# A change to a kernel

A Trainium2 kernel in Tile for eight cores. Each change is traced through the code before it is run; then its result is given, and at the end why.

## The inputs

From the reference program:

~~~python
kernel_name = 'mk_xattn_ffn_d1_seqx_r4_cef4a8'
~~~

The reference program's inputs, by name, type and shape, before any split over the cores:

~~~text
x: bfloat16 [16, 256, 512]
ctx_2048: bfloat16 [16, 256, 512]
L0_xattn_Wq: bfloat16 [256, 256]
L0_xattn_bq: bfloat16 [256]
L0_xattn_Wk: bfloat16 [256, 256]
L0_xattn_bk: bfloat16 [256]
L0_xattn_Wv: bfloat16 [256, 256]
L0_xattn_bv: bfloat16 [256]
L0_xattn_Wo: bfloat16 [256, 256]
L0_xattn_bo: bfloat16 [256]
L0_ffn_A: bfloat16 [8, 64, 512]
L0_ffn_B: bfloat16 [8, 512, 64]
L0_ffn_Wr: bfloat16 [8, 512]
L0_ffn_br: bfloat16 [8]
~~~

## The kernel

This version passes the check below.

~~~python
from concourse import bass, masks, mybir
from concourse.libnrt import ArmIdentity
from concourse.kernels.custom_comms.operand import get_peer_info
F32 = mybir.dt.float32
BF16 = mybir.dt.bfloat16
AF = mybir.ActivationFunctionType
ALU = mybir.AluOpType
ET = mybir.EngineType
N_ARMS = 512
SAFE_SCORE = 60.0
def input_shard_spec():
    sh = (("core_a", "core_b", "hbm"), None, None)
    return {"x": sh, "ctx_2048": sh}
def arm_routes():
    ids = [ArmIdentity(k, n=N_ARMS) for k in range(N_ARMS)]
    pa_of = {(a.node_id_4, a.logical): a.pa for a in ids}
    routes = {}
    for a in ids:
        base = a.logical - a.logical % 8
        dst = pa_of[(a.node_id_4, base)]
        peer = get_peer_info(a.pa, dst)
        counts = []
        for r in range(1, 8):
            counts.append(get_peer_info(pa_of[(a.node_id_4, base + r)], dst).peer_dma_mask.bit_count())
        routes[int(a)] = (a.logical % 8, peer, counts)
    return routes
def kernel(tc, ins, outs):
    nc = tc.nc
    x, ctx = ins["x"], ins["ctx_2048"]
    out = outs[0]
    out_v = out[:, :, :].rearrange("(r b) (c p) t -> b c p r t", b=2, p=128)
    routes = arm_routes()
    with (
        tc.sbuf_pool(name="const", bufs=1) as cp,
        tc.sbuf_pool(name="work", bufs=2) as wp,
        tc.sbuf_pool(name="pexp", bufs=6) as pp,
        tc.psum_pool(name="ps", bufs=1) as ps_all,
    ):
        recv = [[cp.tile([128, 8, 512], BF16, name=f"recv{b}{c}") for c in range(2)] for b in range(2)]
        x_sb = [cp.tile([128, 2, 512], BF16, name=f"x{b}") for b in range(2)]
        c_sb = [cp.tile([128, 2, 512], BF16, name=f"c{b}") for b in range(2)]
        w_n = {n: cp.tile([128, 2, 256], BF16, name=f"wn_{n}") for n in "qkvo"}
        a_n = cp.tile([128, 4, 512], BF16, name="a_n")
        b_n = cp.tile([128, 4, 8, 64], BF16, name="b_n")
        wr_n = cp.tile([8, 512], BF16, name="wr_n")
        rows = {n: cp.tile([1, 256], BF16, name=f"row_{n}") for n in "qkvo"}
        row_br = cp.tile([1, 8], BF16, name="row_br")
        def ld(eng, dst, src):
            eng.dma_start(out=dst, in_=src)
        def wsrc(n):
            return ins[f"L0_xattn_W{n}"][:, :].rearrange("(j p) c -> p j c", p=128)
        def csrc(t, b):
            return t[b, :, :].rearrange("(j p) t -> p j t", p=128)
        def row(n):
            return ins[f"L0_xattn_b{n}"][:].rearrange("(a c) -> a c", a=1)
        ld(nc.sync, x_sb[0][:, 0], csrc(x, 0)[:, 0])
        ld(nc.scalar, x_sb[0][:, 1], csrc(x, 0)[:, 1])
        ld(nc.sync, w_n["k"][:], wsrc("k"))
        ld(nc.scalar, w_n["q"][:], wsrc("q"))
        ld(nc.sync, c_sb[0][:], csrc(ctx, 0))
        ld(nc.sync, rows["k"][:], row("k"))
        ld(nc.sync, rows["q"][:], row("q"))
        ld(nc.sync, w_n["v"][:], wsrc("v"))
        ld(nc.sync, c_sb[1][:], csrc(ctx, 1))
        ld(nc.sync, x_sb[1][:], csrc(x, 1))
        ld(nc.sync, w_n["o"][:], wsrc("o"))
        for n in "vo":
            ld(nc.sync, rows[n][:], row(n))
        ld(nc.sync, a_n[:], ins["L0_ffn_A"][:, :, :].rearrange("e r d -> (e r) d").rearrange("(k p) d -> p k d", p=128))
        ld(nc.sync, wr_n[:], ins["L0_ffn_Wr"][:, :])
        ld(nc.sync, row_br[:], ins["L0_ffn_br"][:].rearrange("(a c) -> a c", a=1))
        bsrc = ins["L0_ffn_B"][:, :, :].rearrange("e (k p) r -> k p e r", p=128)
        for k in range(4):
            ld(nc.sync, b_n[:, k], bsrc[k])
        warm = cp.tile([128, 512], BF16, name="warm")
        nc.vector.memset(warm[:], 0.0)
        one_row = cp.tile([1, 128], BF16, name="one_row")
        nc.vector.memset(one_row[:], 1.0)
        neg_half = cp.tile([128, 2], F32, name="neg_half")
        nc.vector.memset(neg_half[:], -0.5)
        ident = cp.tile([128, 128], BF16, name="ident")
        masks.make_identity(nc, ident[:])
        head_mask = cp.tile([128, 8], F32, name="head_mask")
        nc.gpsimd.memset(head_mask[:], 1.0)
        nc.gpsimd.affine_select(out=head_mask[:], in_=head_mask[:], compare_op=ALU.is_ge, fill=0.0,
                                base=0, pattern=[[-16, 8]], channel_multiplier=1)
        nc.gpsimd.affine_select(out=head_mask[:], in_=head_mask[:], compare_op=ALU.is_ge, fill=0.0,
                                base=15, pattern=[[16, 8]], channel_multiplier=-1)
        iota8 = cp.tile([128, 8], F32, name="iota8")
        nc.gpsimd.iota(iota8[:], pattern=[[1, 8]], base=0, channel_multiplier=0, allow_small_or_imprecise_dtypes=True)
        wT = {n: cp.tile([128, 2, 256], BF16, name=f"wT_{n}") for n in "qkvo"}
        aT = cp.tile([128, 4, 512], BF16, name="aT")
        bT = cp.tile([128, 4, 512], BF16, name="bT")
        wrT = cp.tile([128, 4, 8], BF16, name="wrT")
        bias_all = cp.tile([128, 2, 2], F32, name="bias_all")
        bias_qk = {"k": bias_all[:, 0], "q": bias_all[:, 1]}
        bv_col = cp.tile([128, 2], BF16, name="bv_col")
        bo_col = cp.tile([128, 2], F32, name="bo_col")
        br_bc = cp.tile([128, 8], F32, name="br_bc")
        v_sb = [cp.tile([128, 4, 16, 17], BF16, name=f"v{b}") for b in range(2)]
        for b in range(2):
            nc.gpsimd.memset(v_sb[b][:, :, :, 16:17], 1.0)
        kz = [cp.tile([128, 8, 512], BF16, name=f"kz{b}") for b in range(2)]
        q_sb = [cp.tile([128, 2, 512], BF16, name=f"q{b}") for b in range(2)]
        k_sb = [cp.tile([128, 2, 512], BF16, name=f"k{b}") for b in range(2)]
        head_mask_b = cp.tile([128, 8], BF16, name="head_mask_b")
        nc.gpsimd.tensor_copy(head_mask_b[:], head_mask[:])
        pair_mask = cp.tile([128, 4], F32, name="pair_mask")
        nc.gpsimd.tensor_tensor(pair_mask[:], head_mask[:, 0:4], head_mask[:, 4:8], ALU.add)
        xn1 = [cp.tile([128, 2, 512], BF16, name=f"xn{b}") for b in range(2)]
        o_sb = [[cp.tile([128, 512], BF16, name=f"osb{b}{c}") for c in range(2)] for b in range(2)]
        attnT = [[cp.tile([128, 512], BF16, name=f"attnT{b}{g}") for g in range(2)] for b in range(2)]
        def bank(i, shape, dt=F32):
            key = "_".join(str(v) for v in shape)
            return ps_all.tile(shape, dt, name=f"bank{i}_{key}_{'f' if dt == F32 else 'b'}", offset=2048 * i)
        def m_ps(shape, dt=F32):
            return bank(7, shape, dt)
        def o_psum(shape, dt=F32):
            return bank(6, shape, dt)
        def dummy(ps, n):
            for _ in range(n):
                nc.tensor.matmul(ps, warm[:, 0:128], warm[:, 0:ps.shape[1]], start=True, stop=True)
        def prep_w(n, eng, bk=7):
            ps = bank(bk, [128, 2, 256], BF16)
            for cc in range(2):
                for oc in range(2):
                    nc.tensor.transpose(ps[:, cc, oc * 128:(oc + 1) * 128], w_n[n][:, oc, cc * 128:(cc + 1) * 128], ident[:])
            eng(wT[n][:], ps[:])
        def prep_bias(bk):
            ps = bank(bk, [128, 2, 2])
            for i, n in enumerate("kq"):
                for g in range(2):
                    nc.tensor.matmul(ps[:, i, g:g + 1], rows[n][:, g * 128:(g + 1) * 128], one_row[:, 0:1], start=True, stop=True)
            nc.scalar.copy(bias_all[:], ps[:])
        def prep_bo():
            ps = m_ps([128, 2])
            for g in range(2):
                sl = slice(g * 128, (g + 1) * 128)
                nc.tensor.matmul(ps[:, g:g + 1], rows["o"][:, sl], one_row[:, 0:1], start=True, stop=False)
                for cc in range(2):
                    nc.tensor.matmul(ps[:, g:g + 1], wT["o"][:, cc, sl], bv_col[:, cc:cc + 1], start=False, stop=cc == 1)
            nc.vector.tensor_copy(bo_col[:], ps[:])
        def prep_a(dc0):
            ps = m_ps([128, 2, 512], BF16)
            for i in range(2):
                for k in range(4):
                    nc.tensor.transpose(ps[:, i, k * 128:(k + 1) * 128], a_n[:, k, (dc0 + i) * 128:(dc0 + i + 1) * 128], ident[:])
            nc.vector.tensor_copy(aT[:, dc0:dc0 + 2], ps[:])
        def prep_b(ec0):
            ps = m_ps([128, 2, 512], BF16)
            for i in range(2):
                for k in range(4):
                    nc.tensor.transpose(ps[:, i, k * 128:(k + 1) * 128],
                                        b_n[:, k, 2 * (ec0 + i):2 * (ec0 + i) + 2, :].rearrange("p e r -> p (e r)"), ident[:])
            nc.vector.tensor_copy(bT[:, ec0:ec0 + 2], ps[:])
        def prep_small():
            ps = m_ps([128, 48])
            for g in range(2):
                nc.tensor.matmul(ps[:, g:g + 1], rows["v"][:, g * 128:(g + 1) * 128], one_row[:, 0:1], start=True, stop=True)
            nc.tensor.matmul(ps[:, 8:16], one_row[:], row_br[:], start=True, stop=True)
            for dc in range(4):
                nc.tensor.matmul(ps[:, 16 + 8 * dc:24 + 8 * dc], wr_n[:, dc * 128:(dc + 1) * 128], ident[0:8, 0:8], start=True, stop=True)
            nc.vector.tensor_copy(wrT[:], ps[:, 16:48].rearrange("p (c e) -> p c e", e=8))
            nc.vector.tensor_copy(br_bc[:], ps[:, 8:16])
            nc.vector.tensor_copy(bv_col[:], ps[:, 0:2])
        def rstd(mv, n):
            r = wp.tile([128, n], F32, name=f"rstd{n}")
            nc.vector.tensor_scalar(r[:], mv[:, :, 1], 1e-5, None, ALU.add)
            nc.gpsimd.tensor_tensor(r[:], r[:], neg_half[:, 0:n], ALU.pow)
            return r
        ln = {}
        def ln1_bn(b, j):
            if j == 0:
                ln[b] = (wp.tile([128, 2, 6], F32, name="ln_st2"), wp.tile([128, 2, 2], F32, name="ln_mv2"))
            nc.vector.bn_stats(ln[b][0][:, j], x_sb[b][:, j])
        def ln1_aggr(b):
            st6, mv = ln[b]
            for j in range(2):
                nc.vector.bn_aggr(mv[:, j], st6[:, j])
            ln[b] = (mv, rstd(mv, 2))
        def ln1_apply(b, js=(0, 1)):
            mv, r = ln[b]
            for j in js:
                nc.vector.tensor_scalar(xn1[b][:, j], x_sb[b][:, j], mv[:, j, 0:1], r[:, j:j + 1], ALU.subtract, ALU.mult)
        def proj_mm(n, b, g, ps, cc):
            src = c_sb[b] if n == "k" else xn1[b]
            nc.tensor.matmul(ps, wT[n][:, cc, g * 128:(g + 1) * 128], src[:, cc], start=cc == 0, stop=cc == 1)
        def proj(n, b, g):
            src = c_sb[b] if n == "k" else xn1[b]
            dst = (k_sb if n == "k" else q_sb)[b][:, g]
            ps = m_ps([128, 512])
            for cc in range(2):
                proj_mm(n, b, g, ps[:], cc)
            nc.vector.tensor_scalar(dst, ps[:], bias_qk[n][:, g:g + 1], None, ALU.add)
        def mk_kz(b, g, js, eng):
            for j in js:
                eng.tensor_scalar(kz[b][:, 4 * g + j], k_sb[b][:, g], pair_mask[:, j:j + 1], 0.0, ALU.mult, ALU.add)
        def proj_v(b, ss, bk=7):
            n = len(ss)
            ps = bank(bk, [128, n, 256])
            for i, s in enumerate(ss):
                for cc in range(2):
                    nc.tensor.matmul(ps[:, i], c_sb[b][:, cc, s * 128:(s + 1) * 128], wT["v"][:, cc], start=cc == 0, stop=cc == 1)
            for i, s in enumerate(ss):
                nc.vector.tensor_copy(v_sb[b][:, s, :, 0:16], ps[:, i].rearrange("p (h k) -> p h k", k=16))
        tiles = [(b, g, j, c) for b in range(2) for g in range(2) for j in range(4) for c in range(4)]
        st = {}
        def emit_qk(i):
            b, g, j, c = tiles[i]
            ps = bank(2 * (i % 3), [128, 2, 512])
            for half in range(2):
                rows_ = slice(64 * half, 64 * half + 64)
                nc.tensor.matmul(ps[:, half], kz[b][rows_, 4 * g + j, c * 128:(c + 1) * 128], q_sb[b][rows_, g], start=True, stop=True)
            return ps
        def emit_exp(ps):
            pt = pp.tile([128, 2, 512], BF16, name="p_exp")
            nc.scalar.activation(pt[:], ps[:], AF.Exp, scale=0.25)
            return pt
        def emit_pv(i, pt):
            b, g, j, c = tiles[i]
            jl = j % 2
            if jl == 0 and c == 0:
                st["o"] = o_psum([128, 4, 2, 2, 17])
            o_ps = st["o"]
            for half in range(2):
                for t in range(4):
                    nc.tensor.matmul(o_ps[:, t, jl, half], pt[:, half, t * 128:(t + 1) * 128], v_sb[b][:, c, 8 * g + 4 * half + j],
                                     start=(jl == 0 and c == 0 and half == 0 and t == 0),
                                     stop=(jl == 1 and c == 3 and half == 1 and t == 3), skip_group_check=True)
            if c == 3:
                if j == 0:
                    st["an"] = st["an", b, g] = wp.tile([128, 4, 2, 4, 16], BF16, name="attn_n")
                if i == len(tiles) - 5:
                    divide(st["an"], o_ps, j, [0])
                elif i == len(tiles) - 1:
                    divide(st["an"], o_ps, j - 1, [1])
                elif i == 31:
                    later.append(lambda: divide(st["an"], o_ps, j - 1, [0, 1]))
                elif jl == 1:
                    src = wp.tile([128, 4, 2, 2, 17], F32, name="o_raw")
                    nc.vector.tensor_copy(src[:], o_ps[:])
                    an = st["an"]
                    later.append(lambda: divide(an, src, j - 1, [0, 1], nc.gpsimd))
        later = []
        def divide(an, src, j0, jls, eng=nc.vector):
            n = len(jls)
            rd = wp.tile([128, 4, n, 2], F32, name=f"rden{n}")
            nc.vector.reciprocal(rd[:], src[:, :, jls[0]:jls[0] + n, :, 16])
            for jl in jls:
                eng.tensor_tensor(an[:, :, :, j0 + jl], src[:, :, jl, :, 0:16],
                                        rd[:, :, jl - jls[0]].unsqueeze(3).to_broadcast([128, 4, 2, 16]), ALU.mult)
        def attn_T(ps, ts, an):
            for k, t in enumerate(ts):
                nc.tensor.transpose(ps[:, k * 128:(k + 1) * 128], an[:, t].rearrange("p a h k -> p (a h k)"), ident[:])
        def attn_T_job(b, g):
            ps = m_ps([128, 512], BF16)
            attn_T(ps, range(4), st["an", b, g])
            nc.vector.tensor_copy(attnT[b][g][:], ps[:])
        sq = [cp.tile([128, 4, 512], BF16, name=f"sq{b}") for b in range(2)]
        nrm = [cp.tile([128, 2], BF16, name=f"nrm{b}") for b in range(2)]
        safe = [cp.tile([1, 1], mybir.dt.int32, name=f"safe{b}") for b in range(2)]
        safe_reg = {}
        def squares(b):
            for g in range(2):
                nc.gpsimd.tensor_tensor(sq[b][:, g], k_sb[b][:, g], k_sb[b][:, g], ALU.mult)
                nc.gpsimd.tensor_tensor(sq[b][:, 2 + g], q_sb[b][:, g], q_sb[b][:, g], ALU.mult)
        def norms(b):
            ps = m_ps([128, 2, 2, 4, 8])
            for i in range(4):
                for t in range(4):
                    nc.tensor.matmul(ps[:, i // 2, i % 2, t], sq[b][:, i, t * 128:(t + 1) * 128], head_mask_b[:], start=True, stop=True)
            nc.vector.tensor_reduce(nrm[b][:], ps[:].rearrange("p i g t h -> p i (g t h)"), mybir.AxisListType.X, ALU.max)
        def bound(b):
            ps = m_ps([1, 2, 128])
            for i in range(2):
                nc.tensor.matmul(ps[:, i], nrm[b][:, i:i + 1], ident[:], start=True, stop=True)
            top = wp.tile([1, 2], F32, name="top")
            nc.vector.tensor_reduce(top[:], ps[:], mybir.AxisListType.X, ALU.max)
            prod = wp.tile([1, 1], F32, name="prod")
            nc.vector.tensor_tensor(prod[:], top[:, 0:1], top[:, 1:2], ALU.mult)
            nc.vector.tensor_scalar(safe[b][:], prod[:], 16.0 * SAFE_SCORE * SAFE_SCORE, None, ALU.is_le)
        def load_safe(b):
            safe_reg[b] = nc.values_load(safe[b][0:1, 0:1], min_val=0, max_val=1,
                                         skip_runtime_bounds_check_because="a comparison writes only 0 or 1")
        def redo_attention(b):
            with tc.If(safe_reg[b] == 0):
                for g in range(2):
                    an = wp.tile([128, 4, 8, 16], BF16, name="an_safe")
                    with tc.For_i(0, 8, 1) as h, tc.For_i(0, 4, 1) as t:
                        kh = wp.tile([128, 512], BF16, name="kh_safe")
                        nc.vector.tensor_scalar(kh[:], k_sb[b][:, g], head_mask[:, bass.ds(h, 1)], None, ALU.mult)
                        ps = m_ps([128, 512])
                        nc.tensor.matmul(ps[:], q_sb[b][:, g, bass.ds(t * 128, 128)], kh[:], start=True, stop=True)
                        sc = wp.tile([128, 512], F32, name="sc_safe")
                        nc.vector.tensor_copy(sc[:], ps[:])
                        mx = wp.tile([128, 1], F32, name="mx_safe")
                        nc.vector.tensor_reduce(mx[:], sc[:], mybir.AxisListType.X, ALU.max)
                        nc.vector.tensor_scalar(mx[:], mx[:], -0.25, None, ALU.mult)
                        p = wp.tile([128, 512], BF16, name="p_safe")
                        nc.scalar.activation(p[:], sc[:], AF.Exp, bias=mx[:], scale=0.25)
                        pst = m_ps([128, 512], BF16)
                        for c in range(4):
                            nc.tensor.transpose(pst[:, c * 128:(c + 1) * 128], p[:, c * 128:(c + 1) * 128], ident[:])
                        pT = wp.tile([128, 512], BF16, name="pT_safe")
                        nc.vector.tensor_copy(pT[:], pst[:])
                        po = m_ps([128, 17])
                        for c in range(4):
                            nc.tensor.matmul(po[:], pT[:, c * 128:(c + 1) * 128], v_sb[b][:, c, bass.ds(h + 8 * g, 1), :].rearrange("p a k -> p (a k)"),
                                             start=c == 0, stop=c == 3)
                        rd = wp.tile([128, 1], F32, name="rd_safe")
                        nc.vector.reciprocal(rd[:], po[:, 16:17])
                        nc.vector.tensor_scalar(an[:, bass.ds(t, 1), bass.ds(h, 1), :].rearrange("p a b k -> p (a b k)"), po[:, 0:16], rd[:], None, ALU.mult)
                    ps = m_ps([128, 512], BF16)
                    for c in range(4):
                        nc.tensor.transpose(ps[:, c * 128:(c + 1) * 128], an[:, c].rearrange("p h k -> p (h k)"), ident[:])
                    nc.vector.tensor_copy(attnT[b][g][:], ps[:])
        T = [[dict() for _ in range(2)] for _ in range(2)]
        def wo_mm(b, oc, g, ps, start):
            nc.tensor.matmul(ps, wT["o"][:, g, oc * 128:(oc + 1) * 128], attnT[b][g][:], start=start, stop=g == 1)
        def ln2_stats(d, src):
            st6 = wp.tile([128, 1, 6], F32, name="ln_st1")
            mv = wp.tile([128, 1, 2], F32, name="ln_mv1")
            nc.vector.bn_stats(st6[:, 0], src)
            nc.vector.bn_aggr(mv[:, 0], st6[:, 0])
            d["mv"] = mv
        def xc_T(d, ps, dcs):
            for k, dc in enumerate(dcs):
                nc.tensor.transpose(ps[:, k * 128:(k + 1) * 128], d["xc"][:, dc * 128:(dc + 1) * 128], ident[:])
            if "xT" not in d:
                d["xT"] = wp.tile([128, 512], BF16, name="xT")
        def logits(d, ps):
            logits_mm(d, ps)
            logits_evac(d, ps)
            argmax(d)
        def logits_mm(d, ps):
            for dc in range(4):
                nc.tensor.matmul(ps, d["xT"][:, dc * 128:(dc + 1) * 128], wrT[:, dc], start=dc == 0, stop=dc == 3)
        def logits_evac(d, ps):
            d["lg"] = wp.tile([128, 8], F32, name="lg")
            nc.vector.scalar_tensor_tensor(d["lg"][:], ps, d["r"][:], br_bc[:], ALU.mult, ALU.add)
        def argmax(d):
            lg = d["lg"]
            mx = wp.tile([128, 8], F32, name="mx")
            nc.vector.max(mx[:], lg[:])
            ix = wp.tile([128, 8], mybir.dt.uint32, name="ix")
            nc.vector.max_index(ix[:], mx[:], lg[:])
            d["oh"] = wp.tile([128, 8], F32, name="oh")
            nc.vector.tensor_scalar(d["oh"][:], iota8[:], ix[:, 0:1], None, ALU.is_equal)
            nmx = wp.tile([128, 1], F32, name="nmx")
            nc.vector.tensor_scalar(nmx[:], mx[:, 0:1], -1.0, None, ALU.mult)
            d["nmx"] = nmx
        def weight(d):
            ex = wp.tile([128, 8], F32, name="ex")
            sm = wp.tile([128, 1], F32, name="sm")
            nc.scalar.activation(ex[:], d["lg"][:], AF.Exp, bias=d["nmx"][:], accum_out=sm[:])
            d["sm"] = sm
        def weight2(d):
            w = wp.tile([128, 1], F32, name="wgt")
            nc.vector.reciprocal(w[:], d["sm"][:])
            nc.vector.tensor_scalar(w[:], w[:], d["r"][:], 1.0 / 64.0, ALU.mult, ALU.mult)
            d["w"] = w
        def a_mm(d, ps, half, dcs):
            for dc in dcs:
                nc.tensor.matmul(ps, d["xT"][:, dc * 128:(dc + 1) * 128], aT[:, dc, 256 * half:256 * half + 256],
                                 start=dc == 0, stop=dc == 3)
        def mask_h(d, ps, half):
            if "hm" not in d:
                d["hm"] = wp.tile([128, 512], BF16, name="hm")
                d["hT"] = wp.tile([128, 512], BF16, name="hT")
            nc.vector.tensor_tensor(d["hm"][:, 256 * half:256 * half + 256].rearrange("p (e r) -> p e r", r=64),
                                    ps.rearrange("p (e r) -> p e r", r=64),
                                    d["oh"][:, 4 * half:4 * half + 4].unsqueeze(2).to_broadcast([128, 4, 64]), ALU.mult)
        def hm_T(d, ps, ecs):
            for k, ec in enumerate(ecs):
                nc.tensor.transpose(ps[:, k * 128:(k + 1) * 128], d["hm"][:, ec * 128:(ec + 1) * 128], ident[:])
        def y_mm(d, ps, cs, ecs):
            for ec in ecs:
                nc.tensor.matmul(ps, d["hT"][:, ec * 128:(ec + 1) * 128], bT[:, ec, cs], start=ec == 0, stop=ec == 3)
        def final(d, b, oc, ps, cs):
            nc.vector.scalar_tensor_tensor(o_sb[b][oc][:, cs], ps, d["w"][:], d["x2"][:, cs], ALU.mult, ALU.add)
        HALF = [slice(0, 256), slice(256, 512)]
        FULL = slice(0, 512)
        def t0_wo(oc):
            d = T[0][oc]
            ps = m_ps([128, 512])
            for g in range(2):
                wo_mm(0, oc, g, ps[:], g == 0)
            d["x2"] = wp.tile([128, 512], F32, name="x2")
            nc.vector.scalar_tensor_tensor(d["x2"][:], ps[:], bo_col[:, oc:oc + 1], x_sb[0][:, oc], ALU.add, ALU.add)
            ln2_stats(d, d["x2"][:])
            d["r"] = rstd(d["mv"], 1)
            if oc == 0:
                t0_xc(oc)
        def t0_xc(oc):
            d = T[0][oc]
            d["xc"] = wp.tile([128, 512], BF16, name="xc")
            nc.vector.tensor_scalar(d["xc"][:], d["x2"][:], d["mv"][:, 0, 0:1], None, ALU.subtract)
        def t0_T(oc):
            d = T[0][oc]
            ps = m_ps([128, 512], BF16)
            xc_T(d, ps, range(4))
            nc.vector.tensor_copy(d["xT"][:], ps[:])
        def t0_lg():
            ps = m_ps([128, 2, 8])
            for oc in range(2):
                logits_mm(T[0][oc], ps[:, oc])
            for oc in range(2):
                logits_evac(T[0][oc], ps[:, oc])
        def t0_a(oc, part):
            d = T[0][oc]
            if part == 0:
                d["psh"] = m_ps([128, 2, 256])
            for dc in (2 * part, 2 * part + 1):
                nc.tensor.matmul(d["psh"][:], d["xT"][:, dc * 128:(dc + 1) * 128], aT[:, dc], start=dc == 0, stop=dc == 3)
            if part == 1:
                for half in range(2):
                    mask_h(d, d["psh"][:, half], half)
        def t0_hT(oc):
            d = T[0][oc]
            ps = m_ps([128, 512], BF16)
            hm_T(d, ps, range(4))
            nc.vector.tensor_copy(d["hT"][:], ps[:])
        def t0_y(oc, part):
            d = T[0][oc]
            if part == 0:
                d["psy"] = m_ps([128, 512])
            y_mm(d, d["psy"][:], FULL, range(2 * part, 2 * part + 2))
            if part == 1:
                weight2(d)
                final(d, 0, oc, d["psy"][:], FULL)
        def arms():
            for arm in tc.SwitchCoreId([ET.Pool, ET.SP], n=N_ARMS):
                yield routes[int(arm)]
        def remote(cc, peer, b, c, rank, sem):
            cc.remote_dma(recv[b][c][:, rank], o_sb[b][c][:], remote_sem=sem, pid=peer.peer_pid,
                          routing_id=peer.peer_routing_id, dma_engine_mask=peer.peer_dma_mask)
        GROUPS = [[[1], [2], [4], [5, 6], [3], [7]], [[1, 2], [4, 5, 6], [3, 7]]]
        def send_mid(cc, b, c, sem, entry=False):
            rv = recv[b][c]
            for rank, peer, masks_of in arms():
                if rank == 0:
                    if entry:
                        cc.wait_entry_barrier(synchronizes=[rv[:]])
                    nc.sync.dma_start(out=out_v[b, c][:, 0], in_=o_sb[b][c][:])
                    cc.wait_inc(sem, sum(masks_of), acquire=[rv[:]])
                    nc.sync.dma_start(out=out_v[b, c][:, 1:8], in_=rv[:, 1:8])
                else:
                    remote(cc, peer, b, c, rank, sem)
        def send_last(cc, b, sems):
            sem = {}
            for c in range(2):
                for g in GROUPS[c]:
                    for r in g:
                        sem[c, r] = sems[c * 6 + GROUPS[c].index(g)]
            for rank, peer, masks_of in arms():
                if rank == 0:
                    def own(c):
                        nc.sync.dma_start(out=out_v[b, c][:, 0], in_=o_sb[b][c][:])
                    def rest(c, gs):
                        rv = recv[b][c]
                        for g in gs:
                            sl = slice(g[0], g[-1] + 1, g[-1] - g[-2] if len(g) > 1 else 1)
                            cc.wait_inc(sem[c, g[0]], sum(masks_of[r - 1] for r in g), acquire=[rv[:, sl]])
                            nc.sync.dma_start(out=out_v[b, c][:, sl], in_=rv[:, sl])
                    own(0)
                    rest(0, GROUPS[0][:5])
                    own(1)
                    rest(0, GROUPS[0][5:])
                    rest(1, GROUPS[1])
                else:
                    for c in range(2):
                        remote(cc, peer, b, c, rank, sem[c, rank])
        shared = [recv[b][c][:] for b in range(2) for c in range(2)]
        with (
            tc.collective(replica_groups=[list(range(8))], shared_outs=shared, sems=11) as cc,
            tc.manual_schedule(engines={ET.PE, ET.Activation, ET.DVE, ET.Pool, ET.SP}),
        ):
            sems = cc.sems
            dps = o_psum([128, 512])
            dummy(dps[:], 5)
            ln1_bn(0, 0)
            ln1_bn(0, 1)
            ln1_aggr(0)
            prep_w("k", nc.scalar.copy, 7)
            prep_w("q", nc.scalar.copy, 5)
            dummy(dps[:], 1)
            prep_bias(3)
            kps = bank(4, [128, 512])
            for c2 in range(2):
                proj_mm("k", 0, 0, kps[:], c2)
            ln1_apply(0)
            nc.vector.tensor_scalar(kz[0][:, 0], kps[:], bias_qk["k"][:, 0:1], pair_mask[:, 0:1], ALU.add, ALU.mult)
            prep_w("v", nc.scalar.copy, 7)
            dummy(dps[:], 1)
            qps = [bank(2, [128, 256]), bank(3, [128, 256])]
            for i in range(2):
                for c2 in range(2):
                    nc.tensor.matmul(qps[i][:], wT["q"][:, c2, 0:128], xn1[0][:, c2, i * 256:(i + 1) * 256], start=c2 == 0, stop=c2 == 1)
            nc.vector.tensor_scalar(q_sb[0][:, 0, 0:256], qps[0][:], bias_qk["q"][:, 0:1], None, ALU.add)
            nc.scalar.activation(q_sb[0][:, 0, 256:512], qps[1][:], AF.Identity, bias=bias_qk["q"][:, 0:1])
            nc.scalar.activation(k_sb[0][:, 0], kps[:], AF.Identity, bias=bias_qk["k"][:, 0:1])
            mk_kz(0, 0, range(1, 4), nc.gpsimd)
            proj_v(0, [0], 5)
            proj_v(0, [1], 6)
            L = lambda f, *a: (lambda: f(*a))
            post, last = [], []
            mid = {
                0: [L(proj_v, 0, [2, 3])], 1: [L(proj, "k", 0, 1), L(mk_kz, 0, 1, range(4), nc.gpsimd)], 2: [L(proj, "q", 0, 1), L(squares, 0)],
                3: [L(prep_a, 0)], 4: [L(prep_w, "o", nc.vector.tensor_copy)],
                5: [L(proj, "k", 1, 0), L(ln1_bn, 1, 0)],
                6: [L(proj, "k", 1, 1), L(ln1_bn, 1, 1), L(ln1_aggr, 1), L(mk_kz, 1, 0, range(4), nc.gpsimd), L(mk_kz, 1, 1, range(4), nc.gpsimd)],
                7: [L(prep_a, 2), L(ln1_apply, 1)], 8: [L(norms, 0)], 9: [L(proj, "q", 1, 0)],
                10: [L(proj, "q", 1, 1), L(squares, 1)], 11: [L(proj_v, 1, [0, 1])], 12: [L(attn_T_job, 0, 0)],
                13: [L(proj_v, 1, [2, 3])], 14: [L(prep_b, 0)], 15: [L(prep_b, 2)],
                16: [L(norms, 1)], 17: [L(attn_T_job, 0, 1)],
                18: [L(redo_attention, 0), L(t0_wo, 0)], 19: [L(t0_wo, 1)], 20: [L(t0_T, 0), L(post.append, L(t0_xc, 1))], 21: [L(t0_T, 1)],
                22: [L(post.append, L(t0_a, 0, 0)), L(post.append, L(argmax, T[0][0]))], 23: [L(t0_a, 0, 1), L(weight, T[0][0])],
                24: [L(t0_hT, 0)], 25: [L(t0_y, 0, 0), L(argmax, T[0][1])],
                26: [L(t0_y, 0, 1), L(weight, T[0][1]), L(send_mid, cc, 0, 0, sems[0], True)],
                27: [L(t0_a, 1, 0)], 28: [L(t0_a, 1, 1)], 29: [L(t0_hT, 1)],
                30: [L(t0_y, 1, 0)], 31: [L(t0_y, 1, 1), L(send_mid, cc, 0, 1, sems[1])],
            }
            pre = {
                3: [prep_small], 12: [L(bound, 0)], 15: [L(load_safe, 0)], 16: [prep_bo], 22: [t0_lg], 27: [L(bound, 1)],
                29: [L(attn_T_job, 1, 0)],
            }
            n = len(tiles)
            pts = {}
            for m in range(n // 2):
                for i in (2 * m, 2 * m + 1):
                    pts[i] = emit_exp(emit_qk(i))
                for job in pre.pop(m, []):
                    job()
                if m:
                    emit_pv(2 * m - 2, pts.pop(2 * m - 2))
                for job in mid.pop(m, []):
                    job()
                if m:
                    emit_pv(2 * m - 1, pts.pop(2 * m - 1))
                now, last = last, list(later)
                later.clear()
                if m == 16:
                    now, last = now + last, []
                for job in now + post:
                    job()
                post.clear()
            for job in last:
                job()
            jobs = {**mid, **pre}
            assert not jobs, jobs
            load_safe(1)
            D = T[1]
            def x_wo(oc):
                D[oc]["ps"] = bank(2 + oc, [128, 512])
                nc.tensor.matmul(D[oc]["ps"][:], ident[:], x_sb[1][:, oc], start=True, stop=False)
                wo_mm(1, oc, 0, D[oc]["ps"][:], False)
            x_wo(0)
            emit_pv(n - 2, pts[n - 2])
            emit_pv(n - 1, pts[n - 1])
            x_wo(1)
            dps = bank(5, [128, 512])
            ah = [bank(7, [128, 256], BF16), bank(4, [128, 256], BF16)]
            for i in range(2):
                attn_T(ah[i], range(2 * i, 2 * i + 2), st["an", 1, 1])
            nc.scalar.copy(attnT[1][1][:, 0:256], ah[0][:])
            nc.vector.tensor_copy(attnT[1][1][:, 256:512], ah[1][:])
            dummy(dps[:], 1)
            redo_attention(1)
            for oc in range(2):
                wo_mm(1, oc, 1, D[oc]["ps"][:], False)
            dummy(dps[:], 4)
            for oc in range(2):
                d = D[oc]
                ln2_stats(d, d["ps"][:])
                nm = wp.tile([128, 1], F32, name="nmean")
                nc.vector.tensor_scalar(nm[:], d["mv"][:, 0, 0:1], -1.0, None, ALU.mult)
                d["r"] = rstd(d["mv"], 1)
                d["xc"] = wp.tile([128, 512], BF16, name="xc")
                nc.scalar.activation(d["xc"][:], d["ps"][:], AF.Identity, bias=nm[:])
            def x2_evac(oc):
                d = D[oc]
                d["x2"] = wp.tile([128, 512], F32, name="x2")
                nc.scalar.activation(d["x2"][:], d["ps"][:], AF.Identity, bias=bo_col[:, oc:oc + 1])
            x2_evac(0)
            ta = [[0, 1], [4, 7]]
            def trans(oc):
                for i in range(2):
                    ps = bank(ta[oc][i], [128, 256], BF16)
                    xc_T(D[oc], ps, range(2 * i, 2 * i + 2))
                    (nc.vector.tensor_copy, nc.scalar.copy)[oc](D[oc]["xT"][:, HALF[i]], ps[:])
            trans(0)
            dummy(dps[:], 1)
            lps = bank(6, [128, 8])
            logits(D[0], lps[:])
            psh = [[bank(5, [128, 256]), bank(0, [128, 256])], [None, None]]
            for i in range(2):
                a_mm(D[0], psh[0][i][:], i, range(4))
                mask_h(D[0], psh[0][i][:], i)
            weight(D[0])
            trans(1)
            for i in range(2):
                ha = bank(1 + i, [128, 256], BF16)
                hm_T(D[0], ha, range(2 * i, 2 * i + 2))
                (nc.scalar.copy, nc.vector.tensor_copy)[i](D[0]["hT"][:, HALF[i]], ha[:])
            lps = bank(6, [128, 8])
            logits(D[1], lps[:])
            psh[1] = [bank(4, [128, 256]), bank(7, [128, 256])]
            a_mm(D[1], psh[1][0][:], 0, range(4))
            x2_evac(1)
            weight(D[1])
            psy = [bank(6, [128, 512]), bank(5, [128, 512])]
            y_mm(D[0], psy[0][:], FULL, range(4))
            weight2(D[0])
            mask_h(D[1], psh[1][0][:], 0)
            final(D[0], 1, 0, psy[0][:], FULL)
            a_mm(D[1], psh[1][1][:], 1, range(4))
            mask_h(D[1], psh[1][1][:], 1)
            for i in range(2):
                ha = bank((0, 3)[i], [128, 256], BF16)
                hm_T(D[1], ha, range(2 * i, 2 * i + 2))
                nc.scalar.copy(D[1]["hT"][:, HALF[i]], ha[:])
            y_mm(D[1], psy[1][:], FULL, range(4))
            weight2(D[1])
            final(D[1], 1, 1, psy[1][:], FULL)
            send_last(cc, 1, sems[2:11])
~~~

## The check

Each version is built for the chip and then run in the instruction-level simulator with its race detector on. The run must end, and the outputs must be finite and agree with the reference within bounds. A version can fail by a data race, a semaphore race, a deadlock, NaN or inf, wrong values, a read of memory that it has not written, or a refusal by the build. The simulator fills memory that was never written with NaN and refuses most reads of bytes that still belong to an earlier tile. Tile gives a tile its slot at its first write; tiles of one tag take their slots in the order in which the code first writes them, while other ready work may be reordered; a deadlock over slots is found when the kernel is built. The race detector takes semaphore waits and drains, with what follows from them, as order. Queue order serves between TensorE's matmuls and transposes, except in the row-tile case below; on another engine it does not order a compute instruction's write after an earlier compute instruction's read, whatever the distance. It also counts as data races, when nothing orders them, two engines on one PSUM bank and 32-partition quadrant, reads included; two matmuls from different row tiles of one tiling mode into one bank and quadrant; and two Pool instructions in which different Q7 cores both read or both write the same 16 partitions, the cores being counted from each operand's start partition. A wait on an engine's compute instruction covers its earlier compute instructions. Most reads of SBUF or PSUM bytes last written under another tensor's name are refused, padding included.

## Change 1, to the kernel above

~~~diff
--- before.py
+++ after.py
@@ -89,9 +89,11 @@
         iota8 = cp.tile([128, 8], F32, name="iota8")
         nc.gpsimd.iota(iota8[:], pattern=[[1, 8]], base=0, channel_multiplier=0, allow_small_or_imprecise_dtypes=True)
         wT = {n: cp.tile([128, 2, 256], BF16, name=f"wT_{n}") for n in "qkvo"}
-        aT = cp.tile([128, 4, 512], BF16, name="aT")
+        aT = cp.tile([128, 4, 520], BF16, name="aT")
+        xT1 = cp.tile([128, 2, 512], BF16, name="xT1")
+        hx_sb = cp.tile([128, 2, 512], BF16, name="hx_sb")
+        gT = [cp.tile([128, 520], BF16, name=f"gT{g}") for g in range(2)]
         bT = cp.tile([128, 4, 512], BF16, name="bT")
-        wrT = cp.tile([128, 4, 8], BF16, name="wrT")
         bias_all = cp.tile([128, 2, 2], F32, name="bias_all")
         bias_qk = {"k": bias_all[:, 0], "q": bias_all[:, 1]}
         bv_col = cp.tile([128, 2], BF16, name="bv_col")
@@ -140,12 +142,40 @@
                 for cc in range(2):
                     nc.tensor.matmul(ps[:, g:g + 1], wT["o"][:, cc, sl], bv_col[:, cc:cc + 1], start=False, stop=cc == 1)
             nc.vector.tensor_copy(bo_col[:], ps[:])
+        def center(ap, k):
+            p = ap.shape[0]
+            st6 = wp.tile([p, 6], F32, name=f"ctr_st{p}")
+            mv = wp.tile([p, 2], F32, name=f"ctr_mv{p}")
+            nc.vector.bn_stats(st6[:], ap)
+            nc.vector.bn_aggr(mv[:], st6[:])
+            nc.vector.tensor_scalar(ap, ap, mv[:, 0:1], None, ALU.subtract)
+        def prep_x1():
+            ps = m_ps([128, 2, 512], BF16)
+            for oc in range(2):
+                for k in range(4):
+                    nc.tensor.transpose(ps[:, oc, k * 128:(k + 1) * 128], x_sb[1][:, oc, k * 128:(k + 1) * 128], ident[:])
+            nc.vector.tensor_copy(xT1[:], ps[:])
+        def hx(oc, half):
+            ps = m_ps([128, 256])
+            sl = slice(256 * half, 256 * half + 256)
+            for k in range(4):
+                nc.tensor.matmul(ps[:], xT1[:, oc, k * 128:(k + 1) * 128], aT[:, k, sl], start=k == 0, stop=k == 3)
+            nc.vector.tensor_copy(hx_sb[:, oc, sl], ps[:])
+        def g_mm(an, ps, cols):
+            for k in range(4):
+                nc.tensor.matmul(ps, an[:, k].rearrange("p a h k -> p (a h k)"), aT[:, k, cols], start=k == 0, stop=k == 3)
+        G_COLS = [slice(256, 520), slice(0, 256)]
+        def g0_job(part):
+            sl = G_COLS[part]
+            ps = m_ps([128, sl.stop - sl.start])
+            g_mm(st["an", 1, 0], ps[:], sl)
+            nc.vector.tensor_copy(gT[0][:, sl], ps[:])
         def prep_a(dc0):
             ps = m_ps([128, 2, 512], BF16)
             for i in range(2):
                 for k in range(4):
                     nc.tensor.transpose(ps[:, i, k * 128:(k + 1) * 128], a_n[:, k, (dc0 + i) * 128:(dc0 + i + 1) * 128], ident[:])
-            nc.vector.tensor_copy(aT[:, dc0:dc0 + 2], ps[:])
+            nc.vector.tensor_copy(aT[:, dc0:dc0 + 2, 0:512], ps[:])
         def prep_b(ec0):
             ps = m_ps([128, 2, 512], BF16)
             for i in range(2):
@@ -160,7 +190,7 @@
             nc.tensor.matmul(ps[:, 8:16], one_row[:], row_br[:], start=True, stop=True)
             for dc in range(4):
                 nc.tensor.matmul(ps[:, 16 + 8 * dc:24 + 8 * dc], wr_n[:, dc * 128:(dc + 1) * 128], ident[0:8, 0:8], start=True, stop=True)
-            nc.vector.tensor_copy(wrT[:], ps[:, 16:48].rearrange("p (c e) -> p c e", e=8))
+            nc.vector.tensor_copy(aT[:, :, 512:520], ps[:, 16:48].rearrange("p (c e) -> p c e", e=8))
             nc.vector.tensor_copy(br_bc[:], ps[:, 8:16])
             nc.vector.tensor_copy(bv_col[:], ps[:, 0:2])
         def rstd(mv, n):
@@ -285,7 +315,7 @@
         def redo_attention(b):
             with tc.If(safe_reg[b] == 0):
                 for g in range(2):
-                    an = wp.tile([128, 4, 8, 16], BF16, name="an_safe")
+                    an = st["an", b, g][:].rearrange("p t a j k -> p t (a j) k")
                     with tc.For_i(0, 8, 1) as h, tc.For_i(0, 4, 1) as t:
                         kh = wp.tile([128, 512], BF16, name="kh_safe")
                         nc.vector.tensor_scalar(kh[:], k_sb[b][:, g], head_mask[:, bass.ds(h, 1)], None, ALU.mult)
@@ -314,6 +344,12 @@
                     for c in range(4):
                         nc.tensor.transpose(ps[:, c * 128:(c + 1) * 128], an[:, c].rearrange("p h k -> p (h k)"), ident[:])
                     nc.vector.tensor_copy(attnT[b][g][:], ps[:])
+                if b:
+                    for part in range(2):
+                        g0_job(part)
+                    start_x2(0)
+                    start_x2(1)
+                    start_h()
         T = [[dict() for _ in range(2)] for _ in range(2)]
         def wo_mm(b, oc, g, ps, start):
             nc.tensor.matmul(ps, wT["o"][:, g, oc * 128:(oc + 1) * 128], attnT[b][g][:], start=start, stop=g == 1)
@@ -334,7 +370,7 @@
             argmax(d)
         def logits_mm(d, ps):
             for dc in range(4):
-                nc.tensor.matmul(ps, d["xT"][:, dc * 128:(dc + 1) * 128], wrT[:, dc], start=dc == 0, stop=dc == 3)
+                nc.tensor.matmul(ps, d["xT"][:, dc * 128:(dc + 1) * 128], aT[:, dc, 512:520], start=dc == 0, stop=dc == 3)
         def logits_evac(d, ps):
             d["lg"] = wp.tile([128, 8], F32, name="lg")
             nc.vector.scalar_tensor_tensor(d["lg"][:], ps, d["r"][:], br_bc[:], ALU.mult, ALU.add)
@@ -373,11 +409,30 @@
         def hm_T(d, ps, ecs):
             for k, ec in enumerate(ecs):
                 nc.tensor.transpose(ps[:, k * 128:(k + 1) * 128], d["hm"][:, ec * 128:(ec + 1) * 128], ident[:])
-        def y_mm(d, ps, cs, ecs):
+        def y_mm(d, ps, cs, ecs, first=True, last=True):
             for ec in ecs:
-                nc.tensor.matmul(ps, d["hT"][:, ec * 128:(ec + 1) * 128], bT[:, ec, cs], start=ec == 0, stop=ec == 3)
+                nc.tensor.matmul(ps, d["hT"][:, ec * 128:(ec + 1) * 128], bT[:, ec, cs], start=ec == ecs[0] and first, stop=ec == ecs[-1] and last)
         def final(d, b, oc, ps, cs):
             nc.vector.scalar_tensor_tensor(o_sb[b][oc][:, cs], ps, d["w"][:], d["x2"][:, cs], ALU.mult, ALU.add)
+        D = T[1]
+        def start_x2(oc):
+            if "ps" not in D[oc]:
+                D[oc]["ps"] = bank(2 + oc, [128, 512])
+            nc.tensor.matmul(D[oc]["ps"][:], ident[:], x_sb[1][:, oc], start=True, stop=False)
+            wo_mm(1, oc, 0, D[oc]["ps"][:], False)
+        def start_h():
+            if "lps" not in st:
+                st["lps"] = bank(0, [128, 2, 8])
+                for oc in range(2):
+                    D[oc]["psh"] = bank(4 + oc, [128, 2, 256])
+            for oc in range(2):
+                psh = D[oc]["psh"][:].rearrange("p a r -> p (a r)")
+                wo = wT["o"][:, 0, oc * 128:(oc + 1) * 128]
+                nc.tensor.matmul(psh, ident[:], hx_sb[:, oc], start=True, stop=False, skip_group_check=True)
+                nc.tensor.matmul(psh, wo, gT[0][:, 0:512], start=False, stop=False, skip_group_check=True)
+                for k in range(4):
+                    nc.tensor.matmul(st["lps"][:, oc], xT1[:, oc, k * 128:(k + 1) * 128], aT[:, k, 512:520], start=k == 0, stop=False, skip_group_check=True)
+                nc.tensor.matmul(st["lps"][:, oc], wo, gT[0][:, 512:520], start=False, stop=False, skip_group_check=True)
         HALF = [slice(0, 256), slice(256, 512)]
         FULL = slice(0, 512)
         def t0_wo(oc):
@@ -411,7 +466,7 @@
             if part == 0:
                 d["psh"] = m_ps([128, 2, 256])
             for dc in (2 * part, 2 * part + 1):
-                nc.tensor.matmul(d["psh"][:], d["xT"][:, dc * 128:(dc + 1) * 128], aT[:, dc], start=dc == 0, stop=dc == 3)
+                nc.tensor.matmul(d["psh"][:], d["xT"][:, dc * 128:(dc + 1) * 128], aT[:, dc, 0:512], start=dc == 0, stop=dc == 3)
             if part == 1:
                 for half in range(2):
                     mask_h(d, d["psh"][:, half], half)
@@ -424,7 +479,7 @@
             d = T[0][oc]
             if part == 0:
                 d["psy"] = m_ps([128, 512])
-            y_mm(d, d["psy"][:], FULL, range(2 * part, 2 * part + 2))
+            y_mm(d, d["psy"][:], FULL, range(2 * part, 2 * part + 2), part == 0, part == 1)
             if part == 1:
                 weight2(d)
                 final(d, 0, oc, d["psy"][:], FULL)
@@ -505,13 +560,13 @@
             L = lambda f, *a: (lambda: f(*a))
             post, last = [], []
             mid = {
-                0: [L(proj_v, 0, [2, 3])], 1: [L(proj, "k", 0, 1), L(mk_kz, 0, 1, range(4), nc.gpsimd)], 2: [L(proj, "q", 0, 1), L(squares, 0)],
-                3: [L(prep_a, 0)], 4: [L(prep_w, "o", nc.vector.tensor_copy)],
+                0: [L(proj_v, 0, [2, 3])], 1: [L(post.append, L(center, a_n[:, 0], 0)), L(post.append, L(center, wr_n[:], 4)), L(proj, "k", 0, 1), L(mk_kz, 0, 1, range(4), nc.gpsimd)], 2: [L(post.append, L(center, a_n[:, 1], 1)), L(proj, "q", 0, 1), L(squares, 0)],
+                3: [L(post.append, L(center, a_n[:, 2], 2)), prep_x1], 4: [L(post.append, L(center, a_n[:, 3], 3)), L(prep_w, "o", nc.vector.tensor_copy)],
                 5: [L(proj, "k", 1, 0), L(ln1_bn, 1, 0)],
                 6: [L(proj, "k", 1, 1), L(ln1_bn, 1, 1), L(ln1_aggr, 1), L(mk_kz, 1, 0, range(4), nc.gpsimd), L(mk_kz, 1, 1, range(4), nc.gpsimd)],
-                7: [L(prep_a, 2), L(ln1_apply, 1)], 8: [L(norms, 0)], 9: [L(proj, "q", 1, 0)],
+                7: [L(prep_b, 0), L(ln1_apply, 1)], 8: [L(norms, 0)], 9: [L(proj, "q", 1, 0)],
                 10: [L(proj, "q", 1, 1), L(squares, 1)], 11: [L(proj_v, 1, [0, 1])], 12: [L(attn_T_job, 0, 0)],
-                13: [L(proj_v, 1, [2, 3])], 14: [L(prep_b, 0)], 15: [L(prep_b, 2)],
+                13: [L(proj_v, 1, [2, 3])], 14: [L(prep_b, 2)], 15: [L(hx, 0, 0)],
                 16: [L(norms, 1)], 17: [L(attn_T_job, 0, 1)],
                 18: [L(redo_attention, 0), L(t0_wo, 0)], 19: [L(t0_wo, 1)], 20: [L(t0_T, 0), L(post.append, L(t0_xc, 1))], 21: [L(t0_T, 1)],
                 22: [L(post.append, L(t0_a, 0, 0)), L(post.append, L(argmax, T[0][0]))], 23: [L(t0_a, 0, 1), L(weight, T[0][0])],
@@ -521,8 +576,9 @@
                 30: [L(t0_y, 1, 0)], 31: [L(t0_y, 1, 1), L(send_mid, cc, 0, 1, sems[1])],
             }
             pre = {
-                3: [prep_small], 12: [L(bound, 0)], 15: [L(load_safe, 0)], 16: [prep_bo], 22: [t0_lg], 27: [L(bound, 1)],
-                29: [L(attn_T_job, 1, 0)],
+                3: [prep_small], 8: [L(prep_a, 0)], 12: [L(bound, 0), L(prep_a, 2)], 15: [L(load_safe, 0)], 16: [prep_bo, L(hx, 0, 1)],
+                17: [L(hx, 1, 0)], 18: [L(hx, 1, 1)], 22: [t0_lg], 27: [L(bound, 1)], 28: [L(attn_T_job, 1, 0)],
+                29: [L(g0_job, 0)], 30: [L(g0_job, 1)],
             }
             n = len(tiles)
             pts = {}
@@ -549,77 +605,58 @@
             jobs = {**mid, **pre}
             assert not jobs, jobs
             load_safe(1)
-            D = T[1]
-            def x_wo(oc):
-                D[oc]["ps"] = bank(2 + oc, [128, 512])
-                nc.tensor.matmul(D[oc]["ps"][:], ident[:], x_sb[1][:, oc], start=True, stop=False)
-                wo_mm(1, oc, 0, D[oc]["ps"][:], False)
-            x_wo(0)
             emit_pv(n - 2, pts[n - 2])
+            start_x2(0)
+            start_x2(1)
             emit_pv(n - 1, pts[n - 1])
-            x_wo(1)
-            dps = bank(5, [128, 512])
-            ah = [bank(7, [128, 256], BF16), bank(4, [128, 256], BF16)]
+            start_h()
+            redo_attention(1)
+            ah = [bank(1, [128, 256], BF16), bank(7, [128, 256], BF16)]
             for i in range(2):
                 attn_T(ah[i], range(2 * i, 2 * i + 2), st["an", 1, 1])
             nc.scalar.copy(attnT[1][1][:, 0:256], ah[0][:])
             nc.vector.tensor_copy(attnT[1][1][:, 256:512], ah[1][:])
-            dummy(dps[:], 1)
-            redo_attention(1)
+            gps = [bank(6, [128, 264]), bank(7, [128, 256])]
+            g_mm(st["an", 1, 1], gps[0][:], G_COLS[0])
+            nc.scalar.copy(gT[1][:, G_COLS[0]], gps[0][:])
             for oc in range(2):
                 wo_mm(1, oc, 1, D[oc]["ps"][:], False)
-            dummy(dps[:], 4)
+            g_mm(st["an", 1, 1], gps[1][:], G_COLS[1])
+            nc.scalar.copy(gT[1][:, G_COLS[1]], gps[1][:])
             for oc in range(2):
                 d = D[oc]
                 ln2_stats(d, d["ps"][:])
-                nm = wp.tile([128, 1], F32, name="nmean")
-                nc.vector.tensor_scalar(nm[:], d["mv"][:, 0, 0:1], -1.0, None, ALU.mult)
                 d["r"] = rstd(d["mv"], 1)
-                d["xc"] = wp.tile([128, 512], BF16, name="xc")
-                nc.scalar.activation(d["xc"][:], d["ps"][:], AF.Identity, bias=nm[:])
-            def x2_evac(oc):
+            for oc in range(2):
                 d = D[oc]
                 d["x2"] = wp.tile([128, 512], F32, name="x2")
                 nc.scalar.activation(d["x2"][:], d["ps"][:], AF.Identity, bias=bo_col[:, oc:oc + 1])
-            x2_evac(0)
-            ta = [[0, 1], [4, 7]]
-            def trans(oc):
-                for i in range(2):
-                    ps = bank(ta[oc][i], [128, 256], BF16)
-                    xc_T(D[oc], ps, range(2 * i, 2 * i + 2))
-                    (nc.vector.tensor_copy, nc.scalar.copy)[oc](D[oc]["xT"][:, HALF[i]], ps[:])
-            trans(0)
-            dummy(dps[:], 1)
-            lps = bank(6, [128, 8])
-            logits(D[0], lps[:])
-            psh = [[bank(5, [128, 256]), bank(0, [128, 256])], [None, None]]
-            for i in range(2):
-                a_mm(D[0], psh[0][i][:], i, range(4))
-                mask_h(D[0], psh[0][i][:], i)
-            weight(D[0])
-            trans(1)
-            for i in range(2):
-                ha = bank(1 + i, [128, 256], BF16)
-                hm_T(D[0], ha, range(2 * i, 2 * i + 2))
-                (nc.scalar.copy, nc.vector.tensor_copy)[i](D[0]["hT"][:, HALF[i]], ha[:])
-            lps = bank(6, [128, 8])
-            logits(D[1], lps[:])
-            psh[1] = [bank(4, [128, 256]), bank(7, [128, 256])]
-            a_mm(D[1], psh[1][0][:], 0, range(4))
-            x2_evac(1)
-            weight(D[1])
-            psy = [bank(6, [128, 512]), bank(5, [128, 512])]
-            y_mm(D[0], psy[0][:], FULL, range(4))
-            weight2(D[0])
-            mask_h(D[1], psh[1][0][:], 0)
-            final(D[0], 1, 0, psy[0][:], FULL)
-            a_mm(D[1], psh[1][1][:], 1, range(4))
-            mask_h(D[1], psh[1][1][:], 1)
-            for i in range(2):
-                ha = bank((0, 3)[i], [128, 256], BF16)
-                hm_T(D[1], ha, range(2 * i, 2 * i + 2))
-                nc.scalar.copy(D[1]["hT"][:, HALF[i]], ha[:])
-            y_mm(D[1], psy[1][:], FULL, range(4))
+            wo = [wT["o"][:, 1, oc * 128:(oc + 1) * 128] for oc in range(2)]
+            for half in (1, 0):
+                for oc in range(2):
+                    if half:
+                        nc.tensor.matmul(st["lps"][:, oc], wo[oc], gT[1][:, 512:520], start=False, stop=True, skip_group_check=True)
+                    nc.tensor.matmul(D[oc]["psh"][:, half], wo[oc], gT[1][:, HALF[half]], start=False, stop=half == 0, skip_group_check=True)
+            wps = bank(6, [128, 512])
+            dummy(wps[:], 4)
+            for oc in range(2):
+                d = D[oc]
+                logits_evac(d, st["lps"][:, oc])
+                argmax(d)
+                for half in (1, 0):
+                    mask_h(d, d["psh"][:, half], half)
+                weight(d)
+                hb = [[1, 7], [2, 3]][oc]
+                psy = bank((6, 4)[oc], [128, 512])
+                if oc:
+                    weight2(D[0])
+                    final(D[0], 1, 0, D[0]["psy"][:], FULL)
+                for half in (1, 0):
+                    ha = bank(hb[half], [128, 256], BF16)
+                    hm_T(d, ha, range(2 * half, 2 * half + 2))
+                    nc.scalar.copy(d["hT"][:, HALF[half]], ha[:])
+                y_mm(d, psy[:], FULL, (2, 3, 0, 1))
+                d["psy"] = psy
             weight2(D[1])
-            final(D[1], 1, 1, psy[1][:], FULL)
+            final(D[1], 1, 1, D[1]["psy"][:], FULL)
             send_last(cc, 1, sems[2:11])
~~~

### Trace

1. Hunks in order.
 - `aT` widens to 520 columns and takes over `wrT`. `xT1`, `hx_sb` and `gT` are new bf16 const tiles.
 - `center`, `prep_x1`, `hx`, `g_mm` and `g0_job` are new. They use bank 7 and tags `ctr_st*` and `ctr_mv*`. `prep_a` and `prep_small` write slices of `aT`.
 - `redo_attention` writes `st["an", b, g]` instead of `an_safe`, and for b=1 reruns `g0_job`, `start_x2` and `start_h`.
 - `logits_mm`, `t0_a` and `y_mm` follow the new slices and flags.
 - `start_x2` uses banks 2 and 3. `start_h` uses bank 0 (`lps`, [128,2,8]) and banks 4 and 5 (`psh`).
 - The job tables move `prep_a` to 8 and 12, `attn_T_job(1,0)` to 28, and add the new jobs.
 - The tail is rewritten: `gps` in 6 and 7, `psy` in 6 and 4, `ha` in 1, 7, 2 and 3. No semaphore changes.

2. Are the `aT` bytes written before their first reads? `center(wr_n[:], 4)` runs through `post` at the end of m=1, and `prep_small` in pre 3 writes `aT[:, :, 512:520]`. The four `a_n` centerings end at m=1 to 4. `prep_a(0)` at pre 8 and `prep_a(2)` at pre 12 write `[..., 0:512]`. The first reader is `hx(0,0)` at mid 15, with `xT1` written at mid 3. All writes come first.

3. Does centering keep the meaning? `aT` has the 512-axis on partitions and chunks, and `center` subtracts each row's mean over that axis. An uncentered x2 against a centered A then equals the centered x2 against A. `bo` is constant along the free axis of x2, so it drops out as well, which accounts for `bo_col` being absent from `psh` and `lps`. The algebra holds provided that every part of the sum reaches PSUM.

4. Slots of `attn_n`, bufs=2. Does redo of b=0 at m=18 still find tiles (0,0) and (0,1) in place? Tile (1,0) is made at `emit_pv(35)`, after the m=18 middle jobs, and its first write is the later divide for i=39, which is emitted at m=20. Both old tiles have their last use at m=18, so there is no cycle. For b=1, `(1,0)` and `(1,1)` hold the two slots. The view `"p t a j k -> p t (a j) k"` has strides 64 and 16 with j count 4, which merge.

5. Is `attn_T_job(1,0)` at pre 28 early enough to miss its data? Group (1,0) ends at i=47, `emit_pv(47)` runs at m=24, and its divide runs as a `last` job at m=25. `g0_job` at 29 and 30 follows. That is in order.

6. Bank ownership at the tail. The last scores are i=61 in banks 2 and 3, i=62 in 4 and 5, and i=63 in 0 and 1, all consumed by their exps. `start_x2` and `start_h` write after those readers. `gps[0]` in bank 6 follows the direct divide of `o_ps` at i=63. `ah[1]` in bank 7 is copied out before `gps[1]`. `ha` in 2 and 3 follows `ln2_stats` and the x2 activations. `psy` in bank 4 follows `mask_h` of D[0]. These are tracked reads and writes between tiles, and none asks for a bank whose reader comes later in program order.

7. Now the accumulation bits in `start_h`. For `psh` each bank has one group: `ident`×`hx_sb` with `start=True` over all 512 columns, then adds. Half 1 and half 0 later add with `start=False`, and nothing restarts banks 4 and 5. That closes for `psh`.

8. For `lps` both oc share bank 0: `st["lps"] = bank(0, [128, 2, 8])`, columns 0-7 and 8-15. The run by hand:
 - oc=0, k=0: `start=k == 0` is true, so the bank's bits clear, then columns 0-7 are set. k=1..3 add, and `gT[0][:, 512:520]` adds with `stop=False`. The group stays open.
 - oc=1, k=0: `start=True` again, on columns 8-15 of the same bank and the same four quadrants. The Trainium skill's PSUM page states that the first-matmul flag clears the written bits of the whole 2 KiB bank on the quadrants written, leaving the data. Columns 0-7 therefore lose their bits, and only 8-15 are set again.
 - Later, in the half=1 pass, oc=0: `nc.tensor.matmul(st["lps"][:, oc], wo[oc], gT[1][:, 512:520], start=False, stop=True, ...)`. The bits of columns 0-7 are clear, so this write overwrites. The x·Wr sum and the first head group's term vanish.
 - oc=1: bits set, it adds, and the value is right.

9. Does anything between repair it? `redo_attention(1)` calls `start_h()` again only when unsafe, with the same order and the same clearing. No matmul touches bank 0 between. `skip_group_check=True` silences the check on these groups. By contrast, `emit_pv` puts `start` only on the very first matmul of its shared bank. The older `prep_bo` and `t0_lg` finish one column group before starting the next, so the clearing there harms nothing.

10. Effect: `logits_evac(D[0], st["lps"][:, 0])` scales only the second head group's contribution and adds `br_bc`. `argmax` then picks experts on logits lacking the residual x term, which should carry much of each logit, so `oh` selects a wrong expert for many of the 128 rows. `nmx` and `sm` give a wrong weight too. `final` writes `o_sb[1][0]` from that. All values are finite: `lps` was written, and the softmax sum is at least 1.

11. Remaining places. `y_mm` with `(2, 3, 0, 1)` starts at 2 and stops at 1, and `t0_y` passes first/last by part, so both are single groups. `gT[1]` is written by two scalar copies covering 256:520 and 0:256 before use. `hm` and `hT` keep two slots for two D entries. Matmul widths of 264 and 512 fit a bank. The Pool work is unchanged apart from tile names. SBUF grows by about 6 KiB less the dropped `an_safe` and tail tiles, a small amount. The send code is unchanged.

12. Weighing: slots, banks, first writes and operand legality close. The one fault is the second `start=True` in bank 0 while the first logits group is open, which happens on every schedule because TensorE keeps program order. The forecast is finite wrong outputs for batch 1, first channel half. The residual doubt is whether misrouted rows, scaled by 1/64, exceed the bounds.

Verdict before the run: it gives wrong values (chance of passing: 7 in 100).

### Result

The version deadlocked.

~~~text
concourse.bass_interp.DeadlockException: Deadlock detected!
Tile bank7_128_512_b_2239 (needed by I-2240, InstMatmult from kernel.py::284) is waiting for a slot of tag 'offset=14336 bytes=2048 bufs=1 align_bytes=32' of pool 'ps' (bufs=1); all of that tag's slots are held by bank7_128_2_256_f_2218.
If the tiles on a line above must be live at the same time, raise bufs= for their tag or give some of them another tag.
If tiles on the same bytes must be live at the same time, give one of them other bytes, for example with offset= or a larger ring window.
Core 0, ins I-2241, InstMatmult from kernel.py::284 deadlocked waiting for instruction I-2240, InstMatmult from kernel.py::284 to start in instruction I-2241
Core 0, ins I-2242, InstMatmult from kernel.py::284 deadlocked waiting for instruction I-2240, InstMatmult from kernel.py::284 to start in instruction I-2242
Core 0, ins I-2244, InstTensorCopy from kernel.py::288 deadlocked waiting for instruction I-2242, InstMatmult from kernel.py::284 to complete in instruction I-2244
Core 0, ins I-2244, InstTensorCopy from kernel.py::288 deadlocked waiting for instruction I-2241, InstMatmult from kernel.py::284 to complete in instruction I-2244
Core 0, ins I-2244, InstTensorCopy from kernel.py::288 deadlocked waiting for instruction I-2240, InstMatmult 
~~~

## Trying a fix

The message says that bank7_128_512_b_2239, needed by transpose I-2240 at line 284, waits for bank 7 (offset 14336, bufs=1), held by bank7_128_2_256_f_2218. The copy I-2244 at line 288 makes the waiting job attn_T_job. The holder has the shape of t0_a's psh: t0_a(1, 0) in mid 27 opens it, and t0_a(1, 1) in mid 28 adds to it and reads it. The change put attn_T_job(1, 0) into pre 28, between them, so the holder's last use comes after the waiting TensorE instruction. The transpose must stand outside that pair. Pre 29, its old place, does so, and gT does not need attnT. The other split t0_a and t0_y pairs have no job between. Separately, step 8's second start in lps needs mending: only the first matmul may start bank 0.

~~~diff
--- before.py
+++ after.py
@@ -432,5 +432,5 @@
                 nc.tensor.matmul(psh, wo, gT[0][:, 0:512], start=False, stop=False, skip_group_check=True)
                 for k in range(4):
-                    nc.tensor.matmul(st["lps"][:, oc], xT1[:, oc, k * 128:(k + 1) * 128], aT[:, k, 512:520], start=k == 0, stop=False, skip_group_check=True)
+                    nc.tensor.matmul(st["lps"][:, oc], xT1[:, oc, k * 128:(k + 1) * 128], aT[:, k, 512:520], start=oc == 0 and k == 0, stop=False, skip_group_check=True)
                 nc.tensor.matmul(st["lps"][:, oc], wo, gT[0][:, 512:520], start=False, stop=False, skip_group_check=True)
         HALF = [slice(0, 256), slice(256, 512)]
@@ -578,6 +578,6 @@
             pre = {
                 3: [prep_small], 8: [L(prep_a, 0)], 12: [L(bound, 0), L(prep_a, 2)], 15: [L(load_safe, 0)], 16: [prep_bo, L(hx, 0, 1)],
-                17: [L(hx, 1, 0)], 18: [L(hx, 1, 1)], 22: [t0_lg], 27: [L(bound, 1)], 28: [L(attn_T_job, 1, 0)],
-                29: [L(g0_job, 0)], 30: [L(g0_job, 1)],
+                17: [L(hx, 1, 0)], 18: [L(hx, 1, 1)], 22: [t0_lg], 27: [L(bound, 1)],
+                29: [L(attn_T_job, 1, 0), L(g0_job, 0)], 30: [L(g0_job, 1)],
             }
             n = len(tiles)
~~~

In pre 29 the psh pair has been masked out of bank 7, and both added jobs copy out their own tile before the next. attnT[1][0] is still written before start_x2. In lps the single start clears the bank, so the first write to columns 8-15 overwrites and every later one adds, also when start_h runs again. No space is added. The remaining risk is a fault in the rewritten tail or bf16 rounding near an argmax tie, which the deadlock hid. Chance of passing: 77 in 100.

The patched version passed the check.

The pass confirms that moving the job out of the open `psh` span cures the deadlock. It takes back only that early slot. One sentence before the run is too broad: `argmax` and divide jobs do run between other split `t0_a` and `t0_y` pairs, but none of them takes a tile in bank 7. `pre` 27, before `t0_a(1, 0)`, would serve as well from the code. The `lps` hunk was not run alone, so the pass does not show what the second start would have done, and the patched version was not run on a chip.

## Why change 1 failed

The deciding rule is one holder per slot, which the message reports, and a tile keeps its bank until its last use. The order of the uses comes from the code, where each trip runs `pre` before `mid`. Before the change, `attn_T_job(1, 0)` ran after `mask_h` had emptied `psh`, and that alone protected these lines.

The build stops while the instructions are being ordered, so no program exists and nothing reaches a chip.

The trace in hindsight. Step 5 asked only "is `attn_T_job(1,0)` at pre 28 early enough to miss its data?" and closed with "That is in order". It took ready data as enough and did not ask who held bank 7. Step 6 checked bank ownership only "at the tail", yet step 12 said that slots and banks close, and its "The one fault" with a forecast of wrong values left out the deadlock that decided the run.

Step 4 is off by one trip: the divide for i=39 is queued at m=20 and runs at the end of m=21. Its conclusion stands.

The second `start=True` in bank 0 (step 8) is a fault by the PSUM page, but the build stopped before any values, so its effect was not run. The patched version does not have it: `start=oc == 0 and k == 0`.

To carry over. When a job that takes a single-slot PSUM bank moves within a schedule table, list which tile holds that bank across trips, including accumulations split over two jobs, and check that the new place falls outside every such span.
